# A change to a kernel

A Trainium2 kernel in Tile for eight cores. Each change is traced through the code before it is run; then its result is given, and at the end why.

## The inputs

From the reference program:

~~~python
kernel_name = 'mk_flamingo_gated_d1_seqx_r4_d47246'
~~~

The reference program's inputs, by name, type and shape, before any split over the cores:

~~~text
x: bfloat16 [4, 1024, 256]
ctx_1024: bfloat16 [4, 64, 256]
g_xattn: bfloat16 [1]
g_ffn: bfloat16 [1]
L0_xattn_Wq: bfloat16 [256, 256]
L0_xattn_Wk: bfloat16 [256, 256]
L0_xattn_Wv: bfloat16 [256, 256]
L0_xattn_gru_wih: bfloat16 [768, 256]
L0_xattn_gru_whh: bfloat16 [768, 256]
L0_xattn_gru_bih: bfloat16 [768]
L0_xattn_gru_bhh: bfloat16 [768]
L0_xattn_slot_norm_w: bfloat16 [256]
L0_xattn_input_norm_w: bfloat16 [256]
L0_ffn_gate_w: bfloat16 [16, 256]
L0_ffn_up_w: bfloat16 [16, 1024, 256]
L0_ffn_up_b: bfloat16 [16, 1024]
L0_ffn_gw: bfloat16 [16, 1024, 256]
L0_ffn_gb: bfloat16 [16, 1024]
L0_ffn_down_w: bfloat16 [16, 256, 1024]
L0_ffn_down_b: bfloat16 [16, 256]
L0_ffn_sh_gate_w: bfloat16 [512, 256]
L0_ffn_sh_up_w: bfloat16 [512, 256]
L0_ffn_sh_down_w: bfloat16 [256, 512]
~~~

## The kernel

This version passes the check below. Parts that the changes do not touch are left out, as marked.

~~~python
import math
import concourse.bass as bass
import concourse.tile as tile
from concourse import mybir
from concourse.libnrt import PhysicalAddress, get_dma_mask_from_physical, logical_to_physical_core_id
BF = mybir.dt.bfloat16
F16 = mybir.dt.float16
F32 = mybir.dt.float32
U32 = mybir.dt.uint32
ALU = mybir.AluOpType
ACT = mybir.ActivationFunctionType
AX = mybir.AxisListType
ET = mybir.EngineType
RG = [list(range(8))]
CORES = ("core_a", "core_b", "hbm")
EDGES = (-16.02, -6.0, -3.0, -1.5, -0.5, 0.0, 0.4, 0.7, 0.9, 1.1, 1.3, 1.5, 1.8, 2.2, 3.0, 5.0, 9.0, 16.02)
ROUNDS = 5
CAP = 96
def input_shard_spec():
    return {
        "x": (None, CORES, None),
        "L0_ffn_up_w": (CORES, None, None),
        "L0_ffn_up_b": (CORES, None),
        "L0_ffn_gw": (CORES, None, None),
        "L0_ffn_gb": (CORES, None),
        "L0_ffn_down_w": (CORES, None, None),
        "L0_ffn_down_b": (CORES, None),
    }
def kernel(tc, ins, outs):
    nc = tc.nc
    hd = nc.dram_tensor("hd_rows", [4096, 256], F16)
    dd = [nc.dram_tensor(f"dd_rows{e}", [4096, 256], BF) for e in range(3)]
    with tc.sbuf_pool(name="cst", bufs=1) as P, tc.sbuf_pool(name="wk", bufs=2) as W, \
            tc.psum_pool(name="ps", bufs=1) as PS:
        with tc.manual_schedule(engines={ET.PE, ET.Activation, ET.DVE, ET.Pool, ET.SP}):
            body(tc, nc, ins, outs[0], hd, dd, P, W, PS)
def body(tc, nc, ins, out, hd, dd, P, W, PS):
    V, A, G, T, S = nc.vector, nc.scalar, nc.gpsimd, nc.tensor, nc.sync
    BUFS = {"r": 2, "z": 2, "hn": 2, "m": 1, "wt": 1}
    def ps(tag, shape, dt=F32):
        return PS.tile(shape, dt, tag=tag, name=f"ps_{tag}", bufs=BUFS[tag])
    def after(d, target, why):
        tc.add_manual_dep(d.ins, target.ins.name, mybir.DependencyInfo(
            mybir.DependencyClass.Sync, mybir.DependencyReason.DATA), reason=why)
    def rowsplit(ap):
        return ap.rearrange("(c p) f -> p c f", p=128)
    ctx_sb = P.tile([128, 2, 256], BF, name="ctx_sb")
    S.dma_start(out=ctx_sb[:], in_=ins["ctx_1024"][:, :, :].rearrange("(i j) m f -> (j m) i f", i=2))
    x_sb = P.tile([128, 4, 256], BF, name="x_sb")
    for i in range(2):
        S.dma_start(out=x_sb[:, 2 * i:2 * i + 2, :], in_=ins["x"][2 * i:2 * i + 2, :, :].rearrange("b p f -> p b f"))
    wk_sb = P.tile([128, 2, 256], BF, name="wk_sb")
    A.dma_start(out=wk_sb[:], in_=rowsplit(ins["L0_xattn_Wk"][:, :]))
    wq_sb = P.tile([128, 2, 256], BF, name="wq_sb")
    A.dma_start(out=wq_sb[:], in_=rowsplit(ins["L0_xattn_Wq"][:, :]))
    wih_sb = P.tile([128, 6, 256], BF, name="wih_sb")
    whh_sb = P.tile([128, 6, 256], BF, name="whh_sb")
    wv_sb = P.tile([128, 2, 256], BF, name="wv_sb")
    rows = P.tile([4, 128], BF, name="rows")
    rowsb = P.tile([12, 128], BF, name="rowsb")
# ... lines 61 to 67 left out
    bhn_row = P.tile([1, 256], BF, name="bhn_row")
    S.dma_start(out=bhn_row[:], in_=ins["L0_xattn_gru_bhh"][512:768].rearrange("(o f) -> o f", o=1))
    g_row = P.tile([1, 2], BF, name="g_row")
    S.dma_start(out=g_row[0:1, 0:1], in_=ins["g_xattn"][:].rearrange("(o f) -> o f", o=1))
    S.dma_start(out=g_row[0:1, 1:2], in_=ins["g_ffn"][:].rearrange("(o f) -> o f", o=1))
    gate_sb = P.tile([16, 256], BF, name="gate_sb")
    S.dma_start(out=gate_sb[:], in_=ins["L0_ffn_gate_w"][:, :])
    shg_sb = P.tile([128, 4, 256], BF, name="shg_sb")
    shu_sb = P.tile([128, 4, 256], BF, name="shu_sb")
    shd_sb = P.tile([128, 2, 512], BF, name="shd_sb")
    S.dma_start(out=shg_sb[:], in_=rowsplit(ins["L0_ffn_sh_gate_w"][:, :]))
    S.dma_start(out=shu_sb[:], in_=rowsplit(ins["L0_ffn_sh_up_w"][:, :]))
    rows2 = P.tile([32, 128], BF, name="rows2")
    db_row = P.tile([128, 2, 256], BF, name="db_row")
    raww = P.tile([128, 2, 2, 8, 256], BF, name="raww", tag="big0")
    upw, gww = raww[:, 0], raww[:, 1]
    dww = P.tile([128, 2, 2, 1024], BF, name="dww", tag="big2")
    wbf = P.tile([128, 512], BF, name="wbf")
    V.memset(wbf[:], 0.0)
    ones32 = P.tile([128, 128], F32, name="ones32")
    G.memset(ones32[:], 1.0)
    id32 = P.tile([128, 128], F32, name="id32")
    G.affine_select(out=id32[:], in_=ones32[:], compare_op=ALU.is_equal, fill=0.0, base=0,
                    pattern=[[-1, 128]], channel_multiplier=1)
    mhalf = P.tile([128, 8], F32, name="mhalf")
    G.memset(mhalf[:], -0.5)
    tiny = P.tile([128, 2], F32, name="tiny")
    V.memset(tiny[:], 0.0)
    A.activation(tiny[:, 0:1], tiny[:, 1:2], ACT.Tanh)
    onesc = P.tile([128, 1], F16, name="onesc")
    V.memset(onesc[:], 1.0)
    onesf = P.tile([128, 128], F16, name="onesf")
    G.memset(onesf[:], 1.0)
    onesbf = P.tile([128, 128], BF, name="onesbf")
    V.memset(onesbf[:], 1.0)
    idbf = P.tile([128, 128], BF, name="idbf")
    V.tensor_copy(idbf[:], id32[:])
    id16 = P.tile([128, 128], F16, name="id16")
    V.tensor_copy(id16[:], id32[:])
    idh16 = P.tile([128, 128], F16, name="idh16")
    V.tensor_scalar(idh16[:], id32[:], 0.5, None, op0=ALU.mult)
    ones1 = P.tile([1, 512], BF, name="ones1")
    V.memset(ones1[:], 1.0)
    def keep_warm(n, tag="wt"):
        p = ps(tag, [128, 512])
        for _ in range(n):
            T.matmul(p[:], lhsT=wbf[:, 0:128], rhs=wbf[:], start=True, stop=True)
    keep_warm(7)
    junk = P.tile([128, 256], BF, name="junk")
    cs = P.tile([128, 2], F32, name="cs")
    for i in range(2):
        V.scalar_tensor_tensor(junk[:], ctx_sb[:, i, :], 1.0, ctx_sb[:, i, :], op0=ALU.mult, op1=ALU.mult, accum_out=cs[:, i:i + 1])
    vc = P.tile([128, 2], F32, name="vc")
    V.tensor_scalar(vc[:], cs[:], 1.0 / 256, 1e-6, op0=ALU.mult, op1=ALU.add)
    cr = P.tile([128, 2], F32, name="cr")
    G.tensor_tensor(cr[:], vc[:], mhalf[:, 0:2], op=ALU.pow)
    st6 = P.tile([128, 4, 6], F32, name="st6")
    mv = P.tile([128, 4, 2], F32, name="mv")
# ... lines 126 to 129 left out
    vx5t = P.tile([128, 4], F32, name="vx5")
    vx5 = vx5t[:]
    V.tensor_scalar(vx5, mv[:, :, 1], 1e-5, None, op0=ALU.add)
    rstdt = P.tile([128, 4], F32, name="rstd")
    rstd = rstdt[:]
    G.tensor_tensor(rstd, vx5, mhalf[:, 0:4], op=ALU.pow)
    wihT = P.tile([128, 2, 768], BF, name="wihT")
    whhT = P.tile([128, 2, 768], BF, name="whhT")
    def gruT(src, c, tag):
        p = ps(tag, [128, 6, 128], BF)
        for q in range(6):
            T.transpose(p[:, q, :], src[:, q, 128 * c:128 * (c + 1)], idbf[:])
        return p[:].rearrange("p q f -> p (q f)")
    pn = P.tile([128, 2, 256], F16, name="pn")
    for i in range(2):
        A.activation(pn[:, i, :], ctx_sb[:, i, :], ACT.Identity, scale=cr[:, i:i + 1])
    gq = P.tile([128, 2, 256], F16, name="gq")
# ... lines 147 to 151 left out
    cols = P.tile([128, 16], F32, name="cols")
    wslot16 = P.tile([128, 2], F32, name="wslot16")
# ... lines 154 to 161 left out
    pnT = P.tile([128, 2, 256], F16, name="pnT")
    for c in range(2):
        A.activation(pnT[:, c, :], pp[c][:], ACT.Identity, scale=cols[:, 2 + c:3 + c])
    pwv = ps("wt", [128, 2, 256], BF)
# ... lines 166 to 168 left out
    wvT = P.tile([128, 2, 256], BF, name="wvT")
    A.copy(wvT[:].rearrange("p c f -> p (c f)"), pwv[:].rearrange("p c f -> p (c f)"))
    at = P.tile([128, 2, 256], F16, name="at")
# ... lines 172 to 176 left out
    s0 = P.tile([128, 4, 256], F16, name="s0")
    for b in range(4):
        V.tensor_scalar(s0[:, b, :], x_sb[:, b, :], mv[:, b, 0:1], rstd[:, b:b + 1], op0=ALU.subtract, op1=ALU.mult)
    ms0 = P.tile([128, 4], F32, name="ms0")
# ... lines 181 to 183 left out
    rs = W.tile([128, 4], F32, name="rs")
    G.tensor_tensor(rs[:], ms0[:], mhalf[:, 0:4], op=ALU.pow)
    sl0 = P.tile([128, 2, 512], F16, name="sl0")
# ... lines 187 to 194 left out
    VT = P.tile([128, 2, 256], F16, name="VT")
# ... lines 196 to 203 left out
    xT = P.tile([128, 2, 512], BF, name="xT")
    sl = sl0
    brz = P.tile([128, 4], F32, name="brz")
    tg = P.tile([128, 2], F32, name="tg")
    zh = P.tile([128, 2, 2], F16, name="zh")
    G.memset(zh[:], 0.0)
    eps4 = P.tile([1, 4], F32, name="eps4")
    G.memset(eps4[:], 1024e-6)
    ablk = P.tile([128, 2, 2, 128], F16, name="ablk")
    G.memset(ablk[:], 0.0)
    vp = P.tile([128, 2, 768], F16, name="vp")
    def zero_piece(k):
        e, i = k // 4, k % 4
        return S.dma_start(out=dd[e][1024 * i:1024 * (i + 1), :].rearrange("(p k a) f -> p k (a f)", p=128, k=4),
                           in_=wbf[:].unsqueeze(1).to_broadcast([128, 4, 512]))
    shgT = P.tile([128, 2, 512], BF, name="shgT")
    shuT = P.tile([128, 2, 512], BF, name="shuT")
    shdT = P.tile([128, 4, 256], BF, name="shdT")
    ugT = P.tile([128, 2, 2, 2, 1024], BF, name="ugT", tag="big3")
    upT, gwT = ugT[:, 0], ugT[:, 1]
    dwT = P.tile([128, 2, 8, 256], BF, name="dwT")
    def filler(name, tag, eng):
        p = ps(tag, [128, 8, 128], BF)
        flat = p[:].rearrange("p q f -> p (q f)")
        if name in ("shg", "shu"):
            src, dst = (shg_sb, shgT) if name == "shg" else (shu_sb, shuT)
            for c in range(2):
                for q in range(4):
                    T.transpose(p[:, 4 * c + q, :], src[:, q, 128 * c:128 * (c + 1)], idbf[:])
            d = dst[:].rearrange("p c f -> p (c f)")
        elif name == "xT":
            for c in range(2):
                for b in range(4):
                    T.transpose(p[:, 4 * c + b, :], x_sb[:, b, 128 * c:128 * (c + 1)], idbf[:])
            d = xT[:].rearrange("p c f -> p (c f)")
        elif name == "shd":
            for f in range(4):
                for q in range(2):
                    T.transpose(p[:, 2 * f + q, :], shd_sb[:, q, 128 * f:128 * (f + 1)], idbf[:])
            d = shdT[:].rearrange("p f d -> p (f d)")
        else:
            kind, e, k = name
            if kind == "d":
# ... lines 247 to 249 left out
                d = dwT[:, e, 4 * k:4 * k + 4, :].rearrange("p f d -> p (f d)")
            else:
                src, dst = (upw, upT) if kind == "u" else (gww, gwT)
                for q in range(8):
                    T.transpose(p[:, q, :], src[:, e, q, 128 * k:128 * (k + 1)], idbf[:])
                d = dst[:, e, k, :]
        return lambda: eng(d, flat)
    def values(i):
        for n0, n1 in ((0, 512), (512, 768)):
            p = ps("r" if n0 == 0 else "z", [128, 512])
            for j in range(2):
                T.matmul(p[:, 0:n1 - n0], lhsT=VT[:, j, 128 * i:128 * (i + 1)], rhs=wihT[:, j, n0:n1], start=j == 0, stop=j == 1)
            (V.tensor_copy if i == 0 else A.copy)(vp[:, i, n0:n1], p[:, 0:n1 - n0])
    gw18 = P.tile([128, 2, 18], BF, name="gw18")
    gsq = P.tile([128, 2, 16], BF, name="gsq")
    ax = P.tile([128, 4, 18], F32, name="ax")
    wsum = P.tile([128, 16], F32, name="wsum")
    nrm = P.tile([128, 16], F32, name="nrm")
    lsend = P.tile([128, 8, 10], F32, name="lsend")
    def gate_weights():
        pgt = ps("wt", [128, 2, 16], BF)
        for c in range(2):
            T.transpose(pgt[:, c, :], gate_sb[:, 128 * c:128 * (c + 1)], idbf[0:16, 0:16])
        G.memset(gw18[:, :, 16:18], 1.0 / 256)
        V.tensor_copy(gw18[:, :, 0:16], pgt[:])
        V.scalar_tensor_tensor(gsq[:], gw18[:, :, 0:16], 1.01, gw18[:, :, 0:16], op0=ALU.mult, op1=ALU.mult)
    nsq = P.tile([128, 18], F32, name="nsq")
# ... lines 277 to 290 left out
    def gate_norms():
        phalf = P.tile([128, 16], F32, name="phalf")
        G.memset(phalf[:], 0.5)
        G.tensor_tensor(nrm[:], nsq[:, 0:16], phalf[:], op=ALU.pow)
        G.tensor_copy(lsend[:, :, 8:10], nrm[:].rearrange("p (s e) -> p s e", e=2))
    def fill(name, tag="wt", eng=A.copy):
        return filler(name, tag, eng)
    sq = None
    rc = {}
    for it in range(3):
        pm = ps("m", [128, 512])
        psc = pm[:, 0:256].rearrange("p (b m) -> p b m", b=4)
        if it > 0:
# ... lines 304 to 307 left out
            ms = W.tile([128, 4], F32, name="ms")
            V.tensor_scalar(ms[:], pm[:, 256:260], 1.0 / 256, 1e-6, op0=ALU.mult, op1=ALU.add)
            rs = W.tile([128, 4], F32, name="rs")
# ... lines 311 to 314 left out
        def hid(tag, f0, c, bias):
            p = ps(tag, [128, 512])
            for j in range(2):
                T.matmul(p[:], lhsT=whhT[:, j, f0 + 128 * c:f0 + 128 * (c + 1)], rhs=sl[:, j, :], start=j == 0, stop=j == 1 and not bias)
            if bias:
                T.matmul(p[:], lhsT=bhn_row[0:1, 128 * c:128 * (c + 1)], rhs=ones1[:], start=False, stop=True)
            return p
        if it == 0:
            pwih.append(gruT(wih_sb, 1, "hn"))
            prb = ps("wt", [128, 12], BF)
            T.transpose(prb[:], rowsb[:], idbf[0:12, 0:12])
        else:
            if it == 1:
                gate_sums()
            else:
                routing_consts_a(rc, P, V, id32)
            gr = [hid("r", 0, 0, False)]
            if it == 1:
                keep_warm(2)
        sc = W.tile([128, 4, 64], F32, name="sc")
        pt = []
        for i in range(2):
            V.tensor_mul(sc[:, 2 * i:2 * i + 2], psc[:, 2 * i:2 * i + 2], rs[:, 2 * i:2 * i + 2].unsqueeze(2).to_broadcast([128, 2, 64]))
        if it == 0:
            V.tensor_copy(wihT[:, 1, :], pwih[1])
        for i in range(2):
            p = ps("m" if i == 0 else "z", [128, 128])
            T.transpose(p[:], sc[:, 2 * i:2 * i + 2, :].rearrange("p b m -> p (b m)"), id32[:])
            pt.append(p)
        st = W.tile([128, 4], F32, name="st")
        ex = W.tile([128, 2, 128], F16, name="ex")
        for i in range(2):
            V.tensor_reduce(st[:, i:i + 1], pt[i][:], axis=AX.X, op=ALU.max, negate=True)
        for i in range(2):
            A.activation(ex[:, i, :], pt[i][:], ACT.Exp, bias=st[:, i:i + 1], accum_out=st[:, 2 + i:3 + i])
        ev = W.tile([128, 8, 4], F32, name="ev")
# ... lines 351 to 354 left out
        stb = W.tile([128, 2], F32, name="stb")
        V.tensor_scalar(stb[:], st[:, 0:2], -10.0 * math.log(2.0), None, op0=ALU.add)
        if it == 0:
            pwhh = [gruT(whh_sb, c, "hn") for c in range(2)]
            A.copy(whhT[:, 0, :], pwhh[0])
            V.tensor_copy(whhT[:, 1, :], pwhh[1])
            V.tensor_copy(cols[:, 4:16], prb[:])
# ... lines 362 to 365 left out
            V.tensor_scalar(brz[:], brz[:], 0.5, None, op0=ALU.mult)
            gr = [hid("r", 0, c, False) for c in range(2)]
            gn, gz = [], []
        else:
            if it == 1:
                routing_consts_pool(rc, P, G, ones32)
                gate_norms()
            else:
                routing_consts_b(rc, P, V, id32)
            gr.append(hid("r", 0, 1, False))
            fill(("u", 0, 0) if it == 1 else ("d", 0, 1), "wt", V.tensor_copy)()
            gn = [hid("hn", 512, 0, True)]
        pu_ = ps("m", [128, 512])
        T.matmul(pu_[:, 0:4], lhsT=ones32[0:1, :], rhs=eps4[:], start=True, stop=False, skip_group_check=True)
        xe = W.tile([128, 2, 8], F32, name="xe")
        for i in range(2):
            cmb = A.activation(xe[:, i, :], ev[:, :, i], ACT.Exp, bias=stb[:, i:i + 1], scale=-1.0)
        zs = W.tile([128, 2, 8], F32, name="zs")
        zt = W.tile([128, 2], F32, name="zt")
# ... lines 385 to 389 left out
        for i in range(2):
            T.matmul(pu_[:, 2 * i:2 * i + 2], lhsT=ex[:, i, :], rhs=zh[:, i, :], start=False, stop=True, skip_group_check=True)
        ri = W.tile([128, 4], F16, name="ri")
        with nc.allow_low_precision(reason="fp16 normaliser feeds an fp16 matmul"):
            V.reciprocal(ri[:], pu_[:, 0:4])
        zi = W.tile([128, 2], F32, name="zi")
        V.reciprocal(zi[:], zt[:])
        rb = W.tile([128, 4, 64], F16, name="rb")
        V.tensor_copy(rb[:], ri[:].unsqueeze(2).to_broadcast([128, 4, 64]))
        e2 = W.tile([128, 2, 128], F16, name="e2")
        for i in range(2):
            V.tensor_scalar(e2[:, i, :], ex[:, i, :], zi[:, i:i + 1], None, op0=ALU.mult)
        gn.append(hid("hn", 512, 0 if it == 0 else 1, True))
        pR = pu_[:, 256:512].rearrange("p (i t) -> p i t", i=2)
        for i in range(2):
            T.matmul(pR[:, i, :], lhsT=rb[:, 2 * i:2 * i + 2, :].rearrange("p j m -> p (j m)"), rhs=id16[:], start=True, stop=True)
        if it == 0:
            gn.append(hid("hn", 512, 1, True))
        else:
            gz = [hid("z", 256, c, False) for c in range(2)]
        for j in range(2):
            V.tensor_mul(ablk[64 * j:64 * (j + 1), :, j, :], e2[64 * j:64 * (j + 1)], pR[64 * j:64 * (j + 1)])
        if it == 2:
            routing_consts_c(rc, P, V, id32)
        def gx(p, f0, first):
            for i in range(2):
                T.matmul(p[:, 256 * i:256 * (i + 1)], lhsT=vp[:, i, f0:f0 + 128], rhs=ablk[:, i].rearrange("p j t -> p (j t)"),
                         start=first and i == 0, stop=True, skip_group_check=True)
        loads = []
        if it == 0:
# ... lines 420 to 424 left out
            loads.append(S.dma_start(out=rows2[16:32, :], in_=ins["L0_ffn_gb"][:, :].rearrange("e (c p) -> (e c) p", p=128)))
            loads.append(S.dma_start(out=db_row[:], in_=ins["L0_ffn_down_b"][:, :].unsqueeze(0).to_broadcast([128, 2, 256])))
            loads.append(zero_piece(0))
        elif it == 1:
            loads.append(S.dma_start(out=upw[:, 1], in_=rowsplit(ins["L0_ffn_up_w"][1])))
            loads.append(S.dma_start(out=gww[:, 1], in_=rowsplit(ins["L0_ffn_gw"][1])))
            loads.append(S.dma_start(out=dww[:, 1], in_=rowsplit(ins["L0_ffn_down_w"][1])))
            for k in (1, 2):
                loads.append(zero_piece(k))
        else:
            for k in (3, 4, 5, 6, 7):
                loads.append(zero_piece(k))
        for d in loads:
            after(d, cmb, "keep the queues free for the statistics")
        def act(name, p, func, bias, scale):
            t = W.tile([128, 512], F16, name=name, bufs=1)
            A.activation(t[:], p[:], func, bias=bias, scale=scale)
            return t
        for c in range(2):
            gx(gr[c], 128 * c, False)
        if it == 0:
            gz = [hid("z", 256, c, False) for c in range(2)]
        for c in range(2):
            gx(gz[c], 256 + 128 * c, False)
        tr = [act(f"tr{c}", gr[c], ACT.Tanh, brz[:, c:c + 1], 0.5) for c in range(2)]
        px_, u = [], []
# ... lines 451 to 456 left out
        for c in range(2):
            t = W.tile([128, 512], F16, name=f"u{c}", bufs=1)
            V.scalar_tensor_tensor(t[:], tr[c][:], 1.0, gn[c][:], op0=ALU.add, op1=ALU.mult)
            T.matmul(px_[c][:], lhsT=idh16[:], rhs=t[:], start=False, stop=True, skip_group_check=True)
        evs = [fill(win[0], "wt"), fill(win[1], "hn"), fill(win[2], "hn")]
        n_, zq, wq_ = [], [], []
        for c in range(2):
            tz = act(f"tz{c}", gz[c], ACT.Tanh, brz[:, 2 + c:3 + c], 0.5)
            n_.append(act(f"n{c}", px_[c], ACT.Tanh, cols[:, 8 + c:9 + c], 1.0))
            wc = W.tile([128, 512], F16, name=f"wc{c}", bufs=1)
# ... lines 467 to 469 left out
        nsl = W.tile([128, 2, 512], F16, name="sl")
        if it < 2:
            evs.append(fill(win[3], "r"))
        keep_warm(3, "z")
        sq = W.tile([128, 2, 512], F16, name="sq", bufs=1)
        if it == 2:
            xs = W.tile([128, 2, 512], F16, name="xs", bufs=1)
        zcs = [W.tile([128, 512], F16, name=f"zc{c}", bufs=1) for c in range(2)]
        for c in range(2):
# ... lines 479 to 486 left out
            if c == 0:
                A.activation(sq[:, 0, :], nsl[:, 0, :], ACT.Square)
                if it == 2:
                    G.tensor_mul(xs[:, 0, :], nsl[:, 0, :], xT[:, 0, :])
            else:
                V.tensor_mul(sq[:, 1, :], nsl[:, 1, :], nsl[:, 1, :])
                if it == 2:
# ... lines 494 to 499 left out
        if it == 1:
            mx2 = P.tile([128, 4], F32, name="mx2")
            V.tensor_scalar(mx2[:], mv[:, :, 0], 2.0, None, op0=ALU.mult)
            tgc = P.tile([128, 3], F32, name="tgc")
# ... lines 504 to 516 left out
    for b in range(4):
        for c in range(2):
            T.transpose(pf[b // 2][:, b % 2, 128 * c:128 * (c + 1)], sl[:, c, 128 * b:128 * (b + 1)], id16[:])
    keep_warm(9)
    v1 = P.tile([128, 4], F32, name="v1")
    V.scalar_tensor_tensor(v1[:], pq[:, :, 16], tg[:, 0:1], mx2[:], op0=ALU.mult, op1=ALU.add)
    v3 = P.tile([128, 4], F32, name="v3")
    V.scalar_tensor_tensor(v3[:], pss[:, 0, :], tgc[:, 2:3], vx5, op0=ALU.mult, op1=ALU.add)
    v2 = P.tile([128, 4], F32, name="v2")
    V.scalar_tensor_tensor(v2[:], v1[:], tgc[:, 0:1], pq[:, :, 16], op0=ALU.mult, op1=ALU.mult)
    v4 = P.tile([128, 4], F32, name="v4")
    V.scalar_tensor_tensor(v4[:], pss[:, 1, :], tgc[:, 1:2], v3[:], op0=ALU.mult, op1=ALU.add)
    v5 = P.tile([128, 4], F32, name="v5")
    V.tensor_add(v5[:], v4[:], v2[:])
    v6 = P.tile([128, 4], F32, name="v6")
    G.tensor_scalar(v6[:], v5[:], 1e-5, None, op0=ALU.max)
    r1 = P.tile([128, 4], F32, name="r1")
    G.tensor_tensor(r1[:], v6[:], mhalf[:, 0:4], op=ALU.pow)
    rl = P.tile([128, 4, 17], F32, name="rl")
    V.scalar_tensor_tensor(rl[:], pq[:, :, 0:17], tg[:, 0:1], ax[:, :, 0:17], op0=ALU.mult, op1=ALU.add)
    mw = P.tile([128, 4, 16], F32, name="mw")
    V.tensor_mul(mw[:], rl[:, :, 16:17].to_broadcast([128, 4, 16]), wsum[:].unsqueeze(1).to_broadcast([128, 4, 16]))
    V.tensor_sub(mw[:], rl[:, :, 0:16], mw[:])
    x1 = P.tile([128, 4, 256], F32, name="x1")
    def x1_rows(b):
        V.scalar_tensor_tensor(x1[:, b, :], pf[b // 2][:, b % 2, :], tg[:, 0:1], x_sb[:, b, :], op0=ALU.mult, op1=ALU.add)
    x1_rows(0)
    V.tensor_mul(lsend[:, :, 0:8].rearrange("p s (b e) -> p s b e", e=2),
                 mw[:].rearrange("p b (s e) -> p s b e", e=2),
                 r1[:].unsqueeze(1).unsqueeze(3).to_broadcast([128, 8, 4, 2]))
    L = P.tile([128, 8, 10], F32, name="L")
    with tc.collective(replica_groups=RG, shared_outs=[L[:]], sems=1) as cc:
        (sem,) = cc.sems
        inc = cc.remote_dma_broadcast_einops(L[:], lsend[:], remote_sem=sem, rearrange="R p S f -> S p R f")
        cc.wait_inc(sem, inc, acquire=[L[:]])
    nm1 = P.tile([128, 4], F32, name="nm1")
    V.scalar_tensor_tensor(nm1[:], rl[:, :, 16], -1.0, r1[:], op0=ALU.mult, op1=ALU.mult)
    h16 = P.tile([128, 4, 256], F16, name="h16")
    for b in range(1, 4):
        x1_rows(b)
    for b in range(4):
        if b < 2:
            A.activation(h16[:, b, :], x1[:, b, :], ACT.Identity, bias=nm1[:, b:b + 1], scale=r1[:, b:b + 1])
        else:
            G.tensor_scalar(h16[:, b, :], x1[:, b, :], r1[:, b:b + 1], nm1[:, b:b + 1], op0=ALU.mult, op1=ALU.add)
    plr = [ps("z", [128, 2, 128]) for _ in range(2)]
    lx = P.tile([128, 4, 8, 2, 8], F32, name="lx")
    for b in range(4):
        (V.tensor_copy if b % 2 == 0 else A.copy)(lx[:, b], L[:, :, 2 * b:2 * b + 2].unsqueeze(3).to_broadcast([128, 8, 2, 8]))
        T.transpose(plr[b // 2][:, b % 2, :], lx[:, b].rearrange("p r e j -> p (r e j)"), id32[:])
    keep_warm(6)
    lrt = P.tile([128, 512], F32, name="lrt")
    lr = lrt[:]
    A.copy(lrt[:, 0:256], plr[0][:].rearrange("p b t -> p (b t)"))
    pidx, it512, it32, scst, ustr, c17, crow, one32, _ = rc["pool"]
    jm2, em32, jm4 = rc["a"]
    j1, j0 = rc["b"]
    edw, k17, emat, esel = rc["c"]
    nj = P.tile([128, 2], F32, name="nj")
    nP = P.tile([128, 1], F32, name="nP")
    V.scalar_tensor_tensor(nj[:], em32[:], 1.0, L[:, 0, 8:10], op0=ALU.mult, op1=ALU.mult, accum_out=nP[:])
    t2 = W.tile([128, 2], F32, name="t2")
    V.tensor_scalar(t2[:], j0[:], nP[:, 0:1], None, op0=ALU.mult)
    edn = P.tile([128, 2, 17], F32, name="edn")
    V.tensor_scalar(edn[:], edw[:], nP[:, 0:1], None, op0=ALU.mult)
    V.tensor_copy(lrt[:, 256:512], plr[1][:].rearrange("p b t -> p (b t)"))
    scr = P.tile([128, 512], F16, name="scr")
    scrA = P.tile([128, 512], BF, name="scrA")
    hT16 = P.tile([128, 2, 512], F16, name="hT16")
    acs = P.tile([128, 4, 512], BF, name="acs")
    pend = []
    with tc.collective(replica_groups=RG, shared_outs=[hd[:, :]], sems=1) as cc:
        (sem,) = cc.sems
        inc = cc.remote_dma_broadcast_einops(hd[:, :].rearrange("(R b p) f -> p R b f", R=8, b=4), h16[:], remote_sem=sem, repeat="R p b f -> S p R b f")
        cc.wait_inc(sem, inc, acquire=[hd[:, :]])
    def hT_mm():
        pT = ps("hn", [128, 2, 512], F16)
        for c in range(2):
            for b in range(4):
                T.transpose(pT[:, c, 128 * b:128 * (b + 1)], h16[:, b, 128 * c:128 * (c + 1)], id16[:])
        def rest():
            A.copy(hT16[:].rearrange("p c f -> p (c f)"), pT[:].rearrange("p c f -> p (c f)"))
        return rest
    def shared_mm(f):
        pgg, pu = ps("z", [128, 512]), ps("hn", [128, 512])
        for j in range(2):
            T.matmul(pgg[:], lhsT=shgT[:, j, 128 * f:128 * (f + 1)], rhs=hT16[:, j, :], start=j == 0, stop=j == 1)
        for j in range(2):
            T.matmul(pu[:], lhsT=shuT[:, j, 128 * f:128 * (f + 1)], rhs=hT16[:, j, :], start=j == 0, stop=j == 1)
        def rest():
            sg_ = W.tile([128, 512], F16, name="silu")
            A.activation(sg_[:], pgg[:], ACT.Silu)
            if f == 3:
                V.tensor_mul(acs[:, f, :], pu[:], sg_[:])
                return
            su_ = W.tile([128, 512], F16, name="shup")
            A.copy(su_[:], pu[:])
            G.tensor_mul(acs[:, f, :], su_[:], sg_[:])
        return rest
    els = P.tile([128, 4], F32, name="els")
    Lv = L[:, :, 0:8].rearrange("p r (b e) -> p e r b", e=2)
    vals = P.tile([128, 2, 65], F16, name="vals")
    cnt = [P.tile([128, 2], F32, name=f"cnt{r % 2}") if r < 2 else None for r in range(2)]
    stp = P.tile([128, ROUNDS, 2], F32, name="stp")
    jt2 = P.tile([128, ROUNDS, 2], F32, name="jt2")
    lo0 = P.tile([128, 2], F32, name="lo0")
    wd0 = P.tile([128, 1], F32, name="wd0")
    junk2 = P.tile([128, 2, 17], F32, name="junk2")
    lo = None
    for r in range(ROUNDS):
        ct = cnt[r % 2]
        A.activation(scrA[:], lr, ACT.Sign, bias=t2[:, 1:2], accum_out=ct[:, 1:2])
        V.tensor_scalar(scr[:], lr, t2[:, 0:1], None, op0=ALU.is_ge, op1=ALU.add, accum_out=ct[:, 0:1])
        for rest in pend:
            rest()
        pend = []
        if r == ROUNDS - 1:
            V.tensor_scalar(els[:, 2:4], esel[:], nlast[:, 0:1], None, op0=ALU.mult)
            pc = ps("m", [128, 2, 16])
            for e in range(2):
                T.matmul(pc[:, e, :], lhsT=ones1[0:1, 0:128], rhs=crow[:], start=e == 0, stop=False, skip_group_check=True)
            pls = ps("r", [128, 4])
            T.matmul(pls[:], lhsT=ones32[:], rhs=els[:], start=True, stop=True)
            c32 = W.tile([128, 2, 2, 8], F16, name="c32")
            V.tensor_mul(c32[:], jm4[:], ct[:].unsqueeze(1).unsqueeze(3).to_broadcast([128, 2, 2, 8]))
            T.matmul(pc[:].rearrange("p e q -> p (e q)"), lhsT=onesf[:], rhs=c32[:].rearrange("p e k j -> p (e k j)"),
                     start=False, stop=True, skip_group_check=True)
            evf = fill(("g", 1, 1), "wt")
            V.tensor_copy(vals[:, :, 32:64].rearrange("p e (r b) -> p e r b", r=8), Lv)
            V.tensor_copy(vals[:, :, 64], pidx[:].to_broadcast([128, 2]))
            elb = P.tile([128, 4], F32, name="elb")
            V.tensor_copy(elb[:], pls[:])
            k32 = W.tile([128, 2, 16], F32, name="k32")
            kk2 = W.tile([128, 2], F32, name="kk2")
            for e in range(2):
                V.tensor_scalar(k32[:, e], pc[:, e], 511.5, None, op0=ALU.is_ge, op1=ALU.add, accum_out=kk2[:, e:e + 1])
            thr2 = P.tile([128, 2], F32, name="thr2")
            V.tensor_mul(thr2[:], kk2[:], elb[:, 0:2])
            V.tensor_add(thr2[:], thr2[:], elb[:, 2:4])
            break
        pc = ps("m", [128, 16])
        T.matmul(pc[:], lhsT=ones1[0:1, 0:128], rhs=crow[:], start=True, stop=False)
        c16 = W.tile([128, 16], F16, name="c16")
        V.tensor_mul(c16[:].rearrange("p (k j) -> p k j", k=2), jm2[:], ct[:].unsqueeze(2).to_broadcast([128, 2, 8]))
        T.matmul(pc[:], lhsT=emat[:].rearrange("p r e j -> p (r e j)"), rhs=c16[:], start=False, stop=True)
        if r == 0:
            pend.append(hT_mm())
        elif r < 4:
            pend.append(shared_mm(r - 1))
        if r not in (1, 2):
            keep_warm(2)
        if r == 1:
            G.tensor_scalar(stp[:, :, 0], c17[:], wd0[:, 0:1], None, op0=ALU.mult)
            G.tensor_scalar(stp[:, :, 1], stp[:, :, 0], -1.0, None, op0=ALU.mult)
            G.tensor_scalar(jt2[:, :, 0], stp[:, :, 0], j1[:, 0:1], None, op0=ALU.mult)
            G.tensor_scalar(jt2[:, :, 1], stp[:, :, 1], j1[:, 3:4], None, op0=ALU.mult)
            G.tensor_scalar(els[:, 0:2], esel[:], stp[:, ROUNDS - 1, 0:1], None, op0=ALU.mult)
        elif r > 1:
            nl = W.tile([128, 2], F32, name="nl")
            V.scalar_tensor_tensor(nl[:], stp[:, r - 1, :], kk[:, 0:1], lo[:], op0=ALU.mult, op1=ALU.add)
            lo = nl
        if 0 < r < ROUNDS - 1:
            l2 = W.tile([128, 2], F32, name="l2")
            V.tensor_add(l2[:], lo[:], jt2[:, r + 1, :])
        if r == 0:
# ... lines 682 to 686 left out
            t2 = W.tile([128, 2], F32, name="t2")
            V.scalar_tensor_tensor(t2[:], j1[:, 1:3], wd0[:, 0:1], lo0[:], op0=ALU.mult, op1=ALU.add)
            continue
        k16 = W.tile([128, 16], F32, name="k16")
        kk = W.tile([128, 1], F32, name="kk")
        V.tensor_scalar(k16[:], pc[:], 511.5, None, op0=ALU.is_ge, op1=ALU.add, accum_out=kk[:])
        if r < ROUNDS - 1:
            t2 = W.tile([128, 2], F32, name="t2")
            V.scalar_tensor_tensor(t2[:], stp[:, r, :], kk[:, 0:1], l2[:], op0=ALU.mult, op1=ALU.add)
        if r == ROUNDS - 2:
            nlast = P.tile([128, 1], F32, name="nlast")
            V.scalar_tensor_tensor(nlast[:], stp[:, r, 0:1], kk[:, 0:1], lo[:, 0:1], op0=ALU.mult, op1=ALU.add)
    evf()
    msk = P.tile([128, 2, 32], F16, name="msk")
    V.tensor_tensor(msk[:].rearrange("p e (r b) -> p e r b", r=8), Lv, thr2[:].unsqueeze(2).unsqueeze(3).to_broadcast([128, 2, 8, 4]), op=ALU.is_ge)
    pos = P.tile([128, 2, 32], F16, name="pos")
    pb = []
    V.tensor_tensor_scan(pos[:].rearrange("p e t -> p (e t)"), one32[:], msk[:].rearrange("p e t -> p (e t)"), 0.0, op0=ALU.mult, op1=ALU.add)
    for e in range(2):
        p = ps("m" if e == 0 else "hn", [128, 2])
        for k in range(2):
            T.matmul(p[:, k:k + 1], lhsT=ustr[:, k, :], rhs=pos[:, e, 31:32], start=True, stop=True)
        pb.append(p)
    idx, scor, xg = [], [], []
    pvs = []
    for e in range(2):
        gb_ = W.tile([128, 512], F16, name="geb")
        ge_ = W.tile([128, 512], F16, name="gee")
        V.tensor_scalar(vals[:, e, 0:32], pos[:, e, :], pb[e][:, 0:1], None, op0=ALU.add)
        V.tensor_scalar(gb_[:], it512[:], pb[e][:, 0:1], None, op0=ALU.is_ge)
        V.tensor_scalar(ge_[:], it512[:], pb[e][:, 1:2], -1.0, op0=ALU.is_ge, op1=ALU.mult)
        if e == 0:
            evf = fill(("d", 1, 0), "hn")
        pv = ps("r" if e == 0 else "z", [128, 4, 65])
        for s in range(4):
            T.matmul(pv[:, s, :], lhsT=gb_[:, 128 * s:128 * (s + 1)], rhs=vals[:, e, :], start=True, stop=False)
            T.matmul(pv[:, s, :], lhsT=ge_[:, 128 * s:128 * (s + 1)], rhs=vals[:, e, :], start=False, stop=True)
        if e == 1:
            keep_warm(3, "hn")
        cm = W.tile([128, 4, 32], F32, name="cm")
        V.tensor_tensor(cm[:], pv[:, :, 0:32], scst[:].unsqueeze(2).to_broadcast([128, 4, 32]), op=ALU.is_le)
        tt = P.tile([128, 4], F32, name=f"tt{e}")
        V.tensor_reduce(tt[:], cm[:], axis=AX.X, op=ALU.add)
        ix = P.tile([128, 4], U32, name=f"ix{e}")
        V.scalar_tensor_tensor(ix[:], tt[:], 128.0, pv[:, :, 64], op0=ALU.mult, op1=ALU.add)
        idx.append(ix)
        pvs.append((pv, tt))
        g = P.tile([128, 4, 256], F16, name=f"xg{e}")
        for s in range(4):
            G.indirect_dma_start(out=g[:, s, :], out_offset=None, in_=hd[:, :],
                                 in_offset=bass.IndirectOffsetOnAxis(ap=ix[:, s:s + 1], axis=0))
        xg.append(g)
        if e == 1:
            posv = pos[:, 1, :].rearrange("p (r b) -> p r b", r=8)
            e8 = P.tile([128, 8], F16, name="e8")
            V.memset(e8[:], 0.0)
            V.tensor_copy(e8[:, 1:8], posv[:, 0:7, 3])
            d8 = P.tile([128, 8], F16, name="d8")
            V.tensor_sub(d8[:], posv[:, :, 3], e8[:])
            pb8 = ps("hn", [128, 16])
            T.matmul(pb8[:, 0:8], lhsT=ustr[:, 0, :], rhs=d8[:], start=True, stop=True)
            T.matmul(pb8[:, 8:16], lhsT=onesf[:], rhs=d8[:], start=True, stop=True)
        evf()
        if e == 0:
            evf = shared_mm(3)
    evf = fill(("d", 1, 1), "wt")
    pr2 = ps("m", [128, 32], BF)
    T.transpose(pr2[:], rows2[:], idbf[0:32, 0:32])
    cols2 = P.tile([128, 32], F32, name="cols2")
    A.copy(cols2[:], pr2[:])
    cb32 = rc["cb"]
    cqs = []
    csend = P.tile([128, 8, 2], F32, name="csend")
    def one_hot(e):
        cq = P.tile([128, 4, 32], F32, name=f"cq{e}")
        V.tensor_tensor(cq[:], it32[:].unsqueeze(1).to_broadcast([128, 4, 32]), pvs[e][1][:].unsqueeze(2).to_broadcast([128, 4, 32]), op=ALU.is_equal)
        cqs.append(cq)
    def scores(e):
        cw = W.tile([128, 4, 32], F32, name="cw")
        V.tensor_mul(cw[:], cqs[e][:], pvs[e][0][:, :, 32:64])
        sl_ = P.tile([128, 4], F32, name=f"sl_{e}")
        V.tensor_reduce(sl_[:], cw[:], axis=AX.X, op=ALU.add)
        sc_ = P.tile([128, 4], F32, name=f"sc_{e}")
        A.activation(sc_[:], sl_[:], ACT.Tanh, scale=0.5)
        scor.append(sc_)
    b8 = P.tile([128, 8], F32, name="b8")
    V.scalar_tensor_tensor(b8[:], pb8[:, 0:8], -1.0, e8[:], op0=ALU.add, op1=ALU.subtract)
    rk16 = P.tile([128, 32], F16, name="rk16")
    V.tensor_add(rk16[:].rearrange("p (r b) -> p r b", r=8), posv, b8[:].unsqueeze(2).to_broadcast([128, 8, 4]))
    prk = ps("r", [128, 4, 32])
    for q in range(4):
        T.matmul(prk[:, q, :], lhsT=gb_[:, 128 * q:128 * (q + 1)], rhs=rk16[:], start=True, stop=False)
        T.matmul(prk[:, q, :], lhsT=ge_[:, 128 * q:128 * (q + 1)], rhs=rk16[:], start=False, stop=True)
    mx8 = P.tile([128, 1], F32, name="mx8")
    V.tensor_reduce(mx8[:], pb8[:, 8:16], axis=AX.X, op=ALU.max)
    V.tensor_scalar(csend[:, :, 1], mx8[:].to_broadcast([128, 8]), CAP + 0.5, None, op0=ALU.is_ge)
    rk = P.tile([128, 4], F32, name="rk")
    tok1 = P.tile([128, 4, 32], F32, name="tok1")
    ixf = P.tile([128, 4], F32, name="ixf")
    def ranks():
        cw = W.tile([128, 4, 32], F32, name="cw")
        V.tensor_mul(cw[:], cqs[1][:], prk[:])
        V.tensor_reduce(rk[:], cw[:], axis=AX.X, op=ALU.add)
    def tokens():
        V.tensor_tensor(tok1[:], cb32[:].rearrange("p r b -> p (r b)").unsqueeze(1).to_broadcast([128, 4, 32]),
                        pvs[1][0][:, :, 64:65].to_broadcast([128, 4, 32]), op=ALU.add)
        V.scalar_tensor_tensor(ixf[:], pvs[1][1][:], 128.0, pvs[1][0][:, :, 64], op0=ALU.mult, op1=ALU.add)
    own8 = P.tile([128, 4, 8], F16, name="own8")
    rowc = P.tile([128, 4], U32, name="rowc")
    orank = P.tile([128, 4, 128], F16, name="orank")
    crv = P.tile([128, 8, 2], F32, name="crv")
    late = P.tile([128, 8, 768], BF, name="late", tag="big2")
    oh, p1t = late[:, :, 0:512], late[:, :, 512:768]
    flag = []
    def slot_codes_a():
        G.tensor_mul(tok1[:], tok1[:], cqs[1][:])
        with nc.allow_low_precision(reason="integers up to 512"):
            V.tensor_reduce(own8[:], tok1[:].rearrange("p s (r b) -> p s r b", r=8), axis=AX.X, op=ALU.add)
        for q in range(4):
            G.tensor_scalar(orank[:, q, :], it512[:, 0:128], rk[:, q:q + 1], None, op0=ALU.is_equal)
    def slot_codes_b():
# ... lines 808 to 811 left out
        cd = P.tile([128, 4], F32, name="cd")
# ... lines 813 to 821 left out
        fm = P.tile([128, 4], F32, name="fm")
        G.tensor_tensor(fm[:], crv[:, 0:4, 1], crv[:, 4:8, 1], op=ALU.add)
        G.tensor_tensor(fm[:, 0:2], fm[:, 0:2], fm[:, 2:4], op=ALU.add)
        fi = P.tile([128, 1], U32, name="fi")
# ... lines 826 to 829 left out
    acb = P.tile([128, 2, 8, 512], BF, name="acb", tag="big1")
    xgT = [P.tile([128, 2, 512], F16, name=f"xgT{e}") for e in range(2)]
    def gathered(e, h, tag):
        px = ps(tag, [128, 2, 256], F16)
        for s in range(2):
            for c in range(2):
                T.transpose(px[:, c, 128 * s:128 * (s + 1)], xg[e][:, 2 * h + s, 128 * c:128 * (c + 1)], id16[:])
        A.copy(xgT[e][:, :, 256 * h:256 * (h + 1)], px[:])
    def chunk(e, f, t0=0, n=512, tags=("r", "z")):
        pu, pgg = ps(tags[0], [128, 512]), ps(tags[1], [128, 512])
        for j in range(2):
            T.matmul(pgg[:, 0:n], lhsT=gwT[:, e, j, 128 * f:128 * (f + 1)], rhs=xgT[e][:, j, t0:t0 + n], start=j == 0, stop=j == 1)
        for j in range(2):
            T.matmul(pu[:, 0:n], lhsT=upT[:, e, j, 128 * f:128 * (f + 1)], rhs=xgT[e][:, j, t0:t0 + n], start=j == 0, stop=j == 1)
        sg_ = W.tile([128, 512], F16, name="silu")
        A.activation(sg_[:, 0:n], pgg[:, 0:n], ACT.Silu, bias=cols2[:, 16 + 8 * e + f:17 + 8 * e + f])
        V.scalar_tensor_tensor(acb[:, e, f, t0:t0 + n], pu[:, 0:n], cols2[:, 8 * e + f:8 * e + f + 1], sg_[:, 0:n], op0=ALU.add, op1=ALU.mult)
    sep = P.tile([128, 8], F32, name="sep")
    def down(e):
        scat = []
        for s in range(4):
            p = ps("hn", [128, 256])
            dbs = W.tile([128, 256], F16, name="dbs")
            V.tensor_scalar(dbs[:], db_row[:, e, :], scor[e][:, s:s + 1], None, op0=ALU.mult)
# ... lines 854 to 856 left out
            V.scalar_tensor_tensor(y, p[:], scor[e][:, s:s + 1], dbs[:], op0=ALU.mult, op1=ALU.add)
            d = G.indirect_dma_start(out=dd[e][:, :], out_offset=bass.IndirectOffsetOnAxis(ap=(idx[0] if e == 0 else rowc)[:, s:s + 1], axis=0),
                                     in_=y, in_offset=None)
            G.memset(sep[:, s:s + 1], 0.0)
            for o in scat:
                tc.declare_no_dep(d.ins, o.ins, reason="an expert's slots name distinct rows")
            scat.append(d)
        return scat
    def fence(scat):
        w = G.memset(sep[:, 4:5], 0.0)
        for d in scat:
            after(w, d, "all rows are in place before they are sent")
    ysb = [P.tile([128, 4, 256], BF, name=f"ysb{e}") for e in range(2)]
    p0t = P.tile([128, 8, 4, 256], BF, name="part0", tag="big0")
    p2t = P.tile([128, 8, 4, 256], BF, name="part2", tag="big3")
    one_hot(0)
    gathered(0, 0, "m")
    keep_warm(2, "hn")
    scores(0)
    evf()
    one_hot(1)
    scores(1)
    tokens()
    ranks()
    for h in range(2):
        for f in range(8):
            chunk(0, f, 256 * h, 256, ("r", "z") if f % 2 == 0 else ("hn", "wt"))
            if h == 0 and f == 3:
                gathered(0, 1, "m")
            if h == 0 and f == 5:
                slot_codes_a()
            if h == 1 and f == 0:
                slot_codes_b()
            if h == 1 and f in (2, 4):
                gathered(1, f // 2 - 1, "m")
            if h == 1 and f < 2:
                V.tensor_scalar(scor[f][:], scor[f][:], 0.5, 0.5, op0=ALU.mult, op1=ALU.add)
    def token_one_hots(x):
        V.tensor_scalar(oh[:, x, :], it512[:], crv[:, x, 0:1], None, op0=ALU.is_equal)
# ... lines 896 to 899 left out
    fin = P.tile([128, 4, 256], BF, name="fin")
# ... lines 901 to 911 left out
    def more_rows(cc, sem):
        ov = P.tile([128, 4], F32, name="ov")
        G.tensor_scalar(ov[:], rk[:], CAP - 0.5, None, op0=ALU.is_ge)
        G.tensor_mul(ysb[1][:], ysb[1][:], ov[:].unsqueeze(2).to_broadcast([128, 4, 256]))
        for q in range(4):
            G.indirect_dma_start(out=dd[2][:, :], out_offset=bass.IndirectOffsetOnAxis(ap=idx[1][:, q:q + 1], axis=0),
# ... lines 918 to 924 left out
        G.tensor_add(x1[:], x1[:], p2t[:, 0])
    sums = [ps("r" if b < 2 else "z", [128, 256]) for b in range(4)]
    for b in range(4):
        for f in range(4):
            T.matmul(sums[b][:], lhsT=acs[:, f, 128 * b:128 * (b + 1)], rhs=shdT[:, f, :], start=f == 0, stop=False)
    for b in range(4):
        V.tensor_add(p0t[:, 0:4, b, :], p0t[:, 0:4, b, :], p0t[:, 4:8, b, :])
        for r in range(4):
            T.matmul(sums[b][:], lhsT=idbf[:], rhs=p0t[:, r, b, :], start=False, stop=False)
    keep_warm(3)
    got = P.tile([128, 8, 1], F32, name="got")
    with tc.collective(replica_groups=RG, shared_outs=[p1t, p2t[:], acb[:], got[:]], sems=7) as cc:
# ... lines 937 to 945 left out
        def combine(b):
            for r in range(8):
                T.matmul(sums[b][:], lhsT=oh[0:CAP, r, 128 * b:128 * (b + 1)], rhs=p1t[0:CAP, r, :], start=False, stop=r == 7)
            return V.scalar_tensor_tensor(fin[:, b, :], sums[b][:], tg[:, 1:2], x1[:, b, :], op0=ALU.mult, op1=ALU.add)
        for b in range(4):
            combine(b)
# ... lines 952 to 963 left out
def routing_consts_pool(rc, P, G, ones32):
    pidx = P.tile([128, 1], F32, name="pidx")
    G.iota(pidx[:], pattern=[[0, 1]], base=0, channel_multiplier=1, allow_small_or_imprecise_dtypes=True)
    it512 = P.tile([128, 512], F16, name="it512")
    G.iota(it512[:], pattern=[[1, 512]], base=0, channel_multiplier=0, allow_small_or_imprecise_dtypes=True)
    it32 = P.tile([128, 32], F32, name="it32")
    G.iota(it32[:], pattern=[[1, 32]], base=0, channel_multiplier=0, allow_small_or_imprecise_dtypes=True)
    scst = P.tile([128, 4], F32, name="scst")
    G.iota(scst[:], pattern=[[128, 4]], base=0, channel_multiplier=1, allow_small_or_imprecise_dtypes=True)
    ustr = P.tile([128, 2, 128], F16, name="ustr")
    for k, op in ((0, ALU.is_gt), (1, ALU.is_ge)):
        G.affine_select(out=ustr[:, k, :], in_=ones32[:], compare_op=op, fill=0.0, base=0, pattern=[[1, 128]], channel_multiplier=-1)
    c17 = P.tile([128, ROUNDS], F32, name="c17")
    for r in range(ROUNDS):
        G.memset(c17[:, r:r + 1], 17.0 ** -r)
    crow = P.tile([1, 16], BF, name="crow")
    G.memset(crow[0:1, 0:8], 0.0)
    G.memset(crow[0:1, 8:16], 2048.0)
    one32 = P.tile([128, 64], F16, name="one32")
    G.memset(one32[:], 1.0)
    G.memset(one32[:, 32:33], 0.0)
    edt = P.tile([128, 18], F32, name="edt")
    for k, v in enumerate(EDGES):
        G.memset(edt[:, k:k + 1], v)
    cb32 = P.tile([128, 8, 4], F32, name="cb32")
    G.iota(cb32[:], pattern=[[0, 8], [128, 4]], base=1, channel_multiplier=0, allow_small_or_imprecise_dtypes=True)
    rc["cb"] = cb32
    rc["pool"] = pidx, it512, it32, scst, ustr, c17, crow, one32, edt
def routing_consts_a(rc, P, V, id32):
    jm2 = P.tile([128, 2, 8], F32, name="jm2")
    jm32, jmh = jm2[:, 0], jm2[:, 1]
    V.tensor_reduce(jm32, id32[:].rearrange("p (q j) -> p j q", j=8), axis=AX.X, op=ALU.add)
    V.tensor_scalar(jmh, jm32, 0.5, None, op0=ALU.mult)
    em32 = P.tile([128, 2], F32, name="em32")
    V.tensor_reduce(em32[:], id32[:].rearrange("p (r e j) -> p e r j", e=2, j=8), axis=AX.XY, op=ALU.add)
    jm4 = P.tile([128, 2, 2, 8], F32, name="jm4")
    for e in range(2):
        V.tensor_scalar(jm4[:, e], jm2[:], em32[:, e:e + 1], None, op0=ALU.mult)
    rc["a"] = jm2, em32, jm4
def routing_consts_b(rc, P, V, id32):
    jm2, em32, _ = rc["a"]
# ... lines 1005 to 1007 left out
    j1 = P.tile([128, 4], F32, name="j1")
    jt = P.tile([128, 3, 8], F32, name="jt")
# ... lines 1010 to 1012 left out
    jr = P.tile([128, 3], F32, name="jr")
# ... lines 1014 to 1018 left out
    j0 = P.tile([128, 2], F32, name="j0")
# ... lines 1020 to 1022 left out
def routing_consts_c(rc, P, V, id32):
    em32 = rc["a"][1]
    edt = rc["pool"][8]
    edw = P.tile([128, 2, 17], F32, name="edw")
# ... lines 1027 to 1030 left out
    k17 = P.tile([128, 17], F32, name="k17")
    V.memset(k17[:, 16:17], 1.0)
    emat = P.tile([128, 8, 2, 8], F16, name="emat")
    V.tensor_copy(emat[:], em32[:].unsqueeze(1).unsqueeze(3).to_broadcast([128, 8, 2, 8]))
    esel = P.tile([128, 2], F32, name="esel")
    V.tensor_copy(esel[:, 0:1], id32[:, 0:1])
    V.tensor_copy(esel[:, 1:2], id32[:, 8:9])
    rc["c"] = edw, k17, emat, esel
~~~

## The check

Each version is built for the chip and then run in the instruction-level simulator with its race detector on. The run must end, and the outputs must be finite and agree with the reference within bounds. A version can fail by a data race, a semaphore race, a deadlock, NaN or inf, wrong values, a read of memory that it has not written, or a refusal by the build. The simulator fills memory that was never written with NaN and refuses most reads of bytes that still belong to an earlier tile. Tile gives a tile its slot at its first write; tiles of one tag take their slots in the order in which the code first writes them, while other ready work may be reordered; a deadlock over slots is found when the kernel is built. The race detector takes semaphore waits and drains, with what follows from them, as order. Queue order serves between TensorE's matmuls and transposes, except in the row-tile case below; on another engine it does not order a compute instruction's write after an earlier compute instruction's read, whatever the distance. It also counts as data races, when nothing orders them, two engines on one PSUM bank and 32-partition quadrant, reads included; two matmuls from different row tiles of one tiling mode into one bank and quadrant; and two Pool instructions in which different Q7 cores both read or both write the same 16 partitions, the cores being counted from each operand's start partition. A wait on an engine's compute instruction covers its earlier compute instructions. Most reads of SBUF or PSUM bytes last written under another tensor's name are refused, padding included.

## Change 1, to the kernel above

~~~diff
--- before.py
+++ after.py
@@ -552,18 +552,21 @@
     nm1 = P.tile([128, 4], F32, name="nm1")
     V.scalar_tensor_tensor(nm1[:], rl[:, :, 16], -1.0, r1[:], op0=ALU.mult, op1=ALU.mult)
     h16 = P.tile([128, 4, 256], F16, name="h16")
-    for b in range(1, 4):
-        x1_rows(b)
-    for b in range(4):
+    def h_rows(b):
         if b < 2:
             A.activation(h16[:, b, :], x1[:, b, :], ACT.Identity, bias=nm1[:, b:b + 1], scale=r1[:, b:b + 1])
         else:
             G.tensor_scalar(h16[:, b, :], x1[:, b, :], r1[:, b:b + 1], nm1[:, b:b + 1], op0=ALU.mult, op1=ALU.add)
-    plr = [ps("z", [128, 2, 128]) for _ in range(2)]
+    for b in range(1, 3):
+        x1_rows(b)
+    h_rows(0)
+    h_rows(2)
+    plr = [ps("z", [128, 2, 128]), ps("z", [128, 1, 128]), ps("r", [128, 1, 128])]
     lx = P.tile([128, 4, 8, 2, 8], F32, name="lx")
     for b in range(4):
         (V.tensor_copy if b % 2 == 0 else A.copy)(lx[:, b], L[:, :, 2 * b:2 * b + 2].unsqueeze(3).to_broadcast([128, 8, 2, 8]))
-        T.transpose(plr[b // 2][:, b % 2, :], lx[:, b].rearrange("p r e j -> p (r e j)"), id32[:])
+        T.transpose(plr[max(b - 1, 0)][:, b if b < 2 else 0, :], lx[:, b].rearrange("p r e j -> p (r e j)"), id32[:])
+    x1_rows(3)
     keep_warm(6)
     lrt = P.tile([128, 512], F32, name="lrt")
     lr = lrt[:]
@@ -579,7 +582,10 @@
     V.tensor_scalar(t2[:], j0[:], nP[:, 0:1], None, op0=ALU.mult)
     edn = P.tile([128, 2, 17], F32, name="edn")
     V.tensor_scalar(edn[:], edw[:], nP[:, 0:1], None, op0=ALU.mult)
-    V.tensor_copy(lrt[:, 256:512], plr[1][:].rearrange("p b t -> p (b t)"))
+    for b in (2, 3):
+        V.tensor_copy(lrt[:, 128 * b:128 * (b + 1)], plr[b - 1][:, 0, :])
+    h_rows(3)
+    h_rows(1)
     scr = P.tile([128, 512], F16, name="scr")
     scrA = P.tile([128, 512], BF, name="scrA")
     hT16 = P.tile([128, 2, 512], F16, name="hT16")
@@ -606,12 +612,9 @@
         def rest():
             sg_ = W.tile([128, 512], F16, name="silu")
             A.activation(sg_[:], pgg[:], ACT.Silu)
-            if f == 3:
-                V.tensor_mul(acs[:, f, :], pu[:], sg_[:])
-                return
             su_ = W.tile([128, 512], F16, name="shup")
             A.copy(su_[:], pu[:])
-            G.tensor_mul(acs[:, f, :], su_[:], sg_[:])
+            (G if f < 2 else V).tensor_mul(acs[:, f, :], su_[:], sg_[:])
         return rest
     els = P.tile([128, 4], F32, name="els")
     Lv = L[:, :, 0:8].rearrange("p r (b e) -> p e r b", e=2)
@@ -661,9 +664,9 @@
         T.matmul(pc[:], lhsT=emat[:].rearrange("p r e j -> p (r e j)"), rhs=c16[:], start=False, stop=True)
         if r == 0:
             pend.append(hT_mm())
-        elif r < 4:
-            pend.append(shared_mm(r - 1))
-        if r not in (1, 2):
+        elif 1 < r < 4:
+            pend.append(shared_mm(r - 2))
+        if r != 2:
             keep_warm(2)
         if r == 1:
             G.tensor_scalar(stp[:, :, 0], c17[:], wd0[:, 0:1], None, op0=ALU.mult)
@@ -707,12 +710,19 @@
         for k in range(2):
             T.matmul(p[:, k:k + 1], lhsT=ustr[:, k, :], rhs=pos[:, e, 31:32], start=True, stop=True)
         pb.append(p)
+        if e == 0:
+            pv0 = ps("z", [128, 32])
+            T.matmul(pv0[:], lhsT=id16[:], rhs=pos[:, e, :], start=True, stop=False)
+            T.matmul(pv0[:], lhsT=ustr[:, 0, :], rhs=pos[:, e, 31:32].to_broadcast([128, 32]), start=False, stop=True)
     idx, scor, xg = [], [], []
     pvs = []
     for e in range(2):
         gb_ = W.tile([128, 512], F16, name="geb")
         ge_ = W.tile([128, 512], F16, name="gee")
-        V.tensor_scalar(vals[:, e, 0:32], pos[:, e, :], pb[e][:, 0:1], None, op0=ALU.add)
+        if e == 0:
+            A.copy(vals[:, e, 0:32], pv0[:])
+        else:
+            V.tensor_scalar(vals[:, e, 0:32], pos[:, e, :], pb[e][:, 0:1], None, op0=ALU.add)
         V.tensor_scalar(gb_[:], it512[:], pb[e][:, 0:1], None, op0=ALU.is_ge)
         V.tensor_scalar(ge_[:], it512[:], pb[e][:, 1:2], -1.0, op0=ALU.is_ge, op1=ALU.mult)
         if e == 0:
@@ -722,7 +732,7 @@
             T.matmul(pv[:, s, :], lhsT=gb_[:, 128 * s:128 * (s + 1)], rhs=vals[:, e, :], start=True, stop=False)
             T.matmul(pv[:, s, :], lhsT=ge_[:, 128 * s:128 * (s + 1)], rhs=vals[:, e, :], start=False, stop=True)
         if e == 1:
-            keep_warm(3, "hn")
+            ev3 = shared_mm(3)
         cm = W.tile([128, 4, 32], F32, name="cm")
         V.tensor_tensor(cm[:], pv[:, :, 0:32], scst[:].unsqueeze(2).to_broadcast([128, 4, 32]), op=ALU.is_le)
         tt = P.tile([128, 4], F32, name=f"tt{e}")
@@ -748,7 +758,8 @@
             T.matmul(pb8[:, 8:16], lhsT=onesf[:], rhs=d8[:], start=True, stop=True)
         evf()
         if e == 0:
-            evf = shared_mm(3)
+            evf = shared_mm(2)
+    ev3()
     evf = fill(("d", 1, 1), "wt")
     pr2 = ps("m", [128, 32], BF)
     T.transpose(pr2[:], rows2[:], idbf[0:32, 0:32])
@@ -870,7 +881,11 @@
     p0t = P.tile([128, 8, 4, 256], BF, name="part0", tag="big0")
     p2t = P.tile([128, 8, 4, 256], BF, name="part2", tag="big3")
     one_hot(0)
-    gathered(0, 0, "m")
+    for s in range(2):
+        px = ps("wt" if s == 0 else "m", [128, 2, 128], F16)
+        for c in range(2):
+            T.transpose(px[:, c, :], xg[0][:, s, 128 * c:128 * (c + 1)], id16[:])
+        A.copy(xgT[0][:, :, 128 * s:128 * (s + 1)], px[:])
     keep_warm(2, "hn")
     scores(0)
     evf()
~~~

### Trace

1. The diff, hunk by hunk.
 - h16/plr hunk: new `h_rows(b)`; x1 rows 1 and 2, then h rows 0 and 2, come first. `plr` becomes three tiles (tags z, z, r). `x1_rows(3)` follows the transposes.
 - lrt hunk: two DVE copies of 128 columns replace one of 256; `h_rows(3)` and `h_rows(1)` follow.
 - `rest` in `shared_mm`: always copies `pu` to `su_`; the product runs on Pool for f<2, else DVE.
 - Round loop: `shared_mm(r - 2)` at r=2,3; `keep_warm(2)` also at r=1.
 - pb loop: `pv0` on tag z, two matmuls; `vals[:, 0, 0:32]` now from `A.copy(pv0)`.
 - e==1: `ev3 = shared_mm(3)` replaces `keep_warm(3, "hn")`; e==0 ends with `shared_mm(2)`; `ev3()` after the loop.
 - First gather: two [128,2,128] F16 tiles on tags wt and m replace `gathered(0, 0, "m")`.

2. plr indices. b=0: `plr[0][:,0,:]`; b=1: `plr[0][:,1,:]`; b=2: `plr[1][:,0,:]`; b=3: `plr[2][:,0,:]`. `lrt[:, 0:256]` comes from plr[0]; b=2 fills 256:384 from plr[1], b=3 fills 384:512 from plr[2]. All 512 columns are written before `A.activation(scrA[:], lr, ...)`. Closed.

3. Does the r tile block? The allocation of `pf` is in lines left out. Even if plr[2] must wait for `x1_rows(3)`, that DVE instruction needs only `pf[1]`, tg and x_sb, with the lx copies for b=0 and 2 ahead of it; neither needs plr[2]. No cycle.

4. h16: rows 0 (ACT), 2 (Pool), 3 (Pool), 1 (ACT) are all written before the hd broadcast, each after its x1 row (row 0 before the L collective, rows 1 and 2 before `h_rows(0)`, row 3 before the lrt copies). Tile semaphores order these cross-engine reads. Closed.

5. Shared chunks. r=0 queues hT; r=1 runs its rest and queues nothing; r=2 issues f=0; r=3 runs f=0's rest and issues f=1; r=4 runs f=1's rest, then breaks. f=2 is issued at e=0, f=3 at e=1. All four acs rows are written before `sums`. Pool products read su_ and sg_, both SBUF, so the Trainium skill's ban on PSUM for GpSimd is kept.

6. pv0 values: id16 gives pos, and ustr[:,0] against the broadcast last column gives the sum that `pb[0][:, 0:1]` held. The fp32 sum is rounded to F16 as before. The rhs is one [128,1] column with free step 0, partition still in dim 0; both operands are F16 and the output is 128 bytes of one bank. First matmul start=True, second start=False, nothing between them. Values agree.

7. Tag z, two slots: pv0, pgg2, pv1, pgg3. pv1 takes pv0's slot after the ACT copy to vals. pgg3 needs pgg2's slot, whose reader is the Silu of `evf()`, placed later in the code. Question: does PE wait for ever? The Silu is on ACT; what precedes it there (the copy of vals, the d10 copy) needs no PE work after pgg2. ACT reaches it, the slot is released, PE goes on. No cycle.

8. Tag hn, two slots: pb1, d10, pu2, pu3, pb8. pu2 follows the d10 copy; pu3 follows the DVE reads of pb1 at e=1. pb8 needs pu2's slot, freed by `A.copy(su_[:], pu[:])` inside the later `evf()`. That copy follows the Silu of step 7 and needs nothing from pb8. d8 comes from DVE ahead of the acs product. No cycle.

9. Tag wt, one slot (`"wt": 1`). After the e loop: `evf = fill(("d", 1, 1), "wt")`. `filler` transposes into its wt tile at once and returns `lambda: eng(d, flat)`, with `eng=A.copy` as default. So the wt tile lives until `evf()` runs its ACT copy. Some of the "d" transpose lines are left out, but the tag and the returned lambda are printed.

10. Next use of wt: s=0 of the new loop, `px = ps("wt" if s == 0 else "m", ...)`. `evf()` stands after it: new loop, `keep_warm(2, "hn")`, `scores(0)`, then `evf()`. The px transposes on PE must wait until the d11 tile is released, which needs evf's ACT copy.

11. ACT order from there, as written: `A.copy(cols2)`; `A.copy(xgT[0][:, :, 0:128], px)` for s=0; the same for s=1 from m; the Tanh in `scores(0)`; evf's `A.copy` of dwT. The s=0 copy reads px, so it waits for the PE transposes. Those wait for the wt slot. The slot waits for evf's copy, which stands behind the s=0 copy on the same ACT queue. Unlike steps 7 and 8, the releasing instruction is behind the waiting one on one engine: a cycle.

12. Can a reorder open it? evf's copy is itself ready, so a free scheduler could lift it ahead of the px copy. But the body is under `tc.manual_schedule(engines={ET.PE, ET.Activation, ...})`, which names ACT and PE, so the written order is taken to stand; the Trainium skill gives ACT's queue as strict FIFO. The old code put the first gather on m and the warm-up there on hn, so wt was not asked for while d11 held it. The cycle does not depend on timing.

13. Remaining: s=1 on m waits for `A.copy(cols2)` from pr2, earlier on ACT; closed. The px copies cover xgT columns 0:128 and 128:256, the same as `gathered(0, 0)`; values agree. `prk` on r takes the slot of pls, whose reader `elb` is earlier; closed.

14. Weighing: z, hn, the values and operands all close. The wt tile is requested while its one slot is held by a tile whose only reader is queued later on ACT, behind the reader of the new tile. With written engine order this is a sure cycle over slots, met when the kernel is built. The remaining doubt is whether ACT work may be moved despite the manual schedule. The forecast is a deadlock.

Verdict before the run: it deadlocks (chance of passing: 20 in 100).

### Result

The version deadlocked.

~~~text
concourse.bass_interp.DeadlockException: Deadlock detected!
Tile ps_wt_1463 (needed by I-1464, InstMatmult from kernel.py::887) is waiting for a slot of tag 'wt' of pool 'ps' (bufs=1); all of that tag's slots are held by ps_wt_1415.
If the tiles on a line above must be live at the same time, raise bufs= for their tag or give some of them another tag.
Core 0, ins I-1465, InstMatmult from kernel.py::887 deadlocked waiting for instruction I-1464, InstMatmult from kernel.py::887 to start in instruction I-1465
Core 0, ins I-1466, InstTensorCopy from kernel.py::888 deadlocked waiting for instruction I-1465, InstMatmult from kernel.py::887 to complete in instruction I-1466
Core 0, ins I-1466, InstTensorCopy from kernel.py::888 deadlocked waiting for instruction I-1464, InstMatmult from kernel.py::887 to complete in instruction I-1466
Core 0, ins I-1468, InstMatmult from kernel.py::887 deadlocked waiting for instruction I-1465, InstMatmult from kernel.py::887 to start in instruction I-1468
Core 0, ins I-1470, InstTensorCopy from kernel.py::888 deadlocked waiting for instruction I-1466, InstTensorCopy from kernel.py::888 to start in instruction I-1470
Core 0, ins I-1472, InstMatmult from kernel.py::114 deadlocked waiting for instruction I-1469, InstMatmult from kernel.py::887 to start in instruction I-1472
Core 0, ins I-1473, InstMatmult from kernel.py::114 deadlocked waiting for instruction I-1472, Ins
~~~

## Trying a fix

Steps 9 to 11 found this fault: ps_wt_1463, needed by I-1464 at line 887, waits for ps_wt_1415, the tile of `fill(("d", 1, 1), "wt")`. With the tags and engines as they are, its `evf()` must precede I-1466, the copy at line 888. Moving it keeps both split tiles and their tags.

~~~diff
--- before.py
+++ after.py
@@ -882,4 +882,5 @@
     p2t = P.tile([128, 8, 4, 256], BF, name="part2", tag="big3")
     one_hot(0)
+    evf()
     for s in range(2):
         px = ps("wt" if s == 0 else "m", [128, 2, 128], F16)
@@ -889,5 +890,4 @@
     keep_warm(2, "hn")
     scores(0)
-    evf()
     one_hot(1)
     scores(1)
~~~

The copy that empties the wt tile needs only transposes already issued on PE, so it can run before the gathered rows arrive and before the px copies. The m tile is emptied by the earlier cols2 copy. No tile or instruction is added, so no space total changes. The remaining risk is a later fault in the moved shared chunks that the deadlock hid; their slots and readers appear closed. Chance of passing: 87 in 100.

The patched version passed the check.

The pass confirms that emptying the wt tile before the split gather removes the cycle; the patched version was not run on a chip. The patch cures the fault and keeps both split tiles and their tags. It gives up the later place of the `dwT` copy, which ACT now takes ahead of the px copies and the Tanh. Giving the s=0 tile the two-slot tag `hn` is another place to mend by the code.

## Why change 1 failed

The rule comes from the message and the code: where a tag has one slot, a tile that waits for that slot cannot go ahead of the release of the holder, so the copy that releases it may not stand behind the new tile's reader on one engine whose written order is kept. Before the change, `gathered(0, 0, "m")` and `keep_warm(2, "hn")` kept off wt until `evf()` had been issued.

On a chip. The build stops while the instructions are being ordered, so no program exists and nothing reaches a chip.

The trace in hindsight. The forecast was right. Steps 9 to 11 decided it. Step 12 rested partly on a guess, that the written ACT order stands; the result bears it out, since I-1470 waits for I-1466 to start. Step 9 leaned on the left-out "d" transposes only for their form, not for the tag. Step 3 left the `pf` allocation open; the patched version passes with those lines unchanged, so plr on tag r is not a fault for the checker, nor are the z and hn chains of steps 7 and 8.

To carry over. When a change moves a PSUM tile to another tag under a manual schedule, check whether earlier tiles still hold all of that tag's slots, and whether the instruction that would free one waits, through written engine order or data, for the new tile. Here the tag had one slot, and the freeing copy stood behind the new tile's reader on ACT.
